# Relation-weight high/low split in the relational message phase, done in column blocks on the scalar and vector engines

A Trainium2 kernel in raw Bass, reviewed for correctness before it was run.

## The reference

~~~python
import numpy as np
import jax
import jax.numpy as jnp
def _softmax(x, axis=-1):
    return jax.nn.softmax(x, axis=axis)
def _gelu(x):
    return jax.nn.gelu(x, approximate=True)
def _silu(x):
    return jax.nn.silu(x)
def _sigmoid(x):
    return jax.nn.sigmoid(x)
def _layernorm(x, axis=-1, eps=1e-05):
    m = jnp.mean(x, axis=axis, keepdims=True)
    v = jnp.var(x, axis=axis, keepdims=True)
    return (x - m) / jnp.sqrt(v + eps)
def _scatter_add(tgt, idx, src, axis=0):
    return tgt.at[idx].add(src)
def _segment_sum(src, seg, n):
    return jax.ops.segment_sum(src, seg, n)
kernel_name = 'mk_gnn_preln_d2_gnn_r8_dc8ca7'
def setup_inputs(seed: int=0):
    np.random.seed(seed)
    _w = jnp.asarray
    def _rec_inputs():
        import jax
        import jax.numpy as jnp
        _gk = jax.random.key(seed)
        x = -0.0001126 + 1 * jax.random.normal(jax.random.fold_in(_gk, 1), (1250, 768), jnp.float32)
        src = jax.random.randint(jax.random.fold_in(_gk, 2), (20000,), 0, 1250, jnp.int32)
        dst = jnp.minimum((1250 * jax.random.uniform(jax.random.fold_in(_gk, 3), (20000,)) ** 2.0).astype(jnp.int32), 9999)
        _o = jnp.argsort(dst, stable=True)
        src = src[_o]
        dst = dst[_o]
        edge_type_34 = jax.random.randint(jax.random.fold_in(_gk, 12), (20000,), 0, 34, jnp.int32)
        return (x, src, dst, edge_type_34)
    x, src, dst, edge_type_34 = _rec_inputs()
    def _L0_gnn_setup():
        import jax, jax.numpy as jnp
        import numpy as np
        N_NODES = 1250
        NEG_SLOPE = 0.2
        EPS = 1e-16
        def gat_layer(x, W, att_src, att_dst, bias, src, dst, heads, out_ch, concat):
            n = x.shape[0]
            h = (x @ W.T).reshape(n, heads, out_ch)
            a_src = jnp.einsum('nhc,hc->nh', h, att_src)
            a_dst = jnp.einsum('nhc,hc->nh', h, att_dst)
            e = a_src[src] + a_dst[dst]
            e = jax.nn.leaky_relu(e, NEG_SLOPE)
            m = jax.ops.segment_max(e, dst, num_segments=n)
            ex = jnp.exp(e - m[dst])
            denom = jax.ops.segment_sum(ex, dst, num_segments=n)
            alpha = ex / (denom[dst] + EPS)
            msg = alpha[:, :, None] * h[src]
            out = jax.ops.segment_sum(msg, dst, num_segments=n)
            if concat:
                out = out.reshape(n, heads * out_ch)
            else:
                out = out.mean(axis=1)
            return out + bias
        key = jax.random.key(seed)
        ks = jax.random.split(key, 12)
        x = jax.random.normal(ks[0], (N_NODES, 768), dtype=jnp.float32)
        edge_index = jax.random.randint(ks[1], (2, 20000), 0, N_NODES, dtype=jnp.int64)
        s1 = 1.0 / np.sqrt(768.0)
        W1 = jax.random.normal(ks[2], (8 * 128, 768), dtype=jnp.float32) * s1
        att_src1 = jax.random.normal(ks[3], (8, 128), dtype=jnp.float32) * (1.0 / np.sqrt(128.0))
        att_dst1 = jax.random.normal(ks[4], (8, 128), dtype=jnp.float32) * (1.0 / np.sqrt(128.0))
        b1 = jnp.zeros((8 * 128,), dtype=jnp.float32)
        s2 = 1.0 / np.sqrt(1024.0)
        W2 = jax.random.normal(ks[5], (1 * 768, 1024), dtype=jnp.float32) * s2
        att_src2 = jax.random.normal(ks[6], (1, 768), dtype=jnp.float32) * (1.0 / np.sqrt(768.0))
        att_dst2 = jax.random.normal(ks[7], (1, 768), dtype=jnp.float32) * (1.0 / np.sqrt(768.0))
        b2 = jnp.zeros((768,), dtype=jnp.float32)
        return {'x': x, 'edge_index': edge_index, 'W1': W1, 'att_src1': att_src1, 'att_dst1': att_dst1, 'b1': b1, 'W2': W2, 'att_src2': att_src2, 'att_dst2': att_dst2, 'b2': b2}
    _L0_gnn_all = _L0_gnn_setup()
    _L0_gnn_in = {k: v for k, v in _L0_gnn_all.items() if k in ('W1', 'att_src1', 'att_dst1', 'b1', 'W2', 'att_src2', 'att_dst2', 'b2')}
    del _L0_gnn_all
    def _L1_gnn_setup():
        import jax, jax.numpy as jnp
        import numpy as np
        N_NODES = 1250
        N_EDGES = 12500
        N_REL = 34
        DIM = 768
        def _graph_encoder(x, edge_index, edge_type, W_rel, W_root, b_rgcn, W_gcn, b_gcn):
            n = x.shape[0]
            src, dst = (edge_index[0], edge_index[1])
            ones = jnp.ones((src.shape[0],), dtype=x.dtype)
            seg = edge_type * n + dst
            agg = jax.ops.segment_sum(x[src], seg, num_segments=N_REL * n)
            cnt = jax.ops.segment_sum(ones, seg, num_segments=N_REL * n)
            mean = agg.reshape(N_REL, n, -1) / jnp.maximum(cnt, 1.0).reshape(N_REL, n, 1)
            h1 = jnp.einsum('rni,rio->no', mean, W_rel) + x @ W_root + b_rgcn
            xw = h1 @ W_gcn
            deg = jax.ops.segment_sum(ones, dst, num_segments=n) + 1.0
            dinv = jax.lax.rsqrt(deg)
            norm = dinv[src] * dinv[dst]
            out = jax.ops.segment_sum(xw[src] * norm[:, None], dst, num_segments=n)
            out = out + xw * (dinv * dinv)[:, None]
            return out + b_gcn
        key = jax.random.key(seed)
        ks = jax.random.split(key, 6)
        scale = 1.0 / np.sqrt(DIM)
        x = jax.random.normal(ks[0], (N_NODES, DIM), dtype=jnp.float32)
        edge_index = jax.random.randint(ks[1], (2, N_EDGES), 0, N_NODES, dtype=jnp.int32)
        edge_type = jax.random.randint(ks[2], (N_EDGES,), 0, N_REL, dtype=jnp.int32)
        W_rel = jax.random.normal(ks[3], (N_REL, DIM, DIM), dtype=jnp.float32) * scale
        W_root = jax.random.normal(ks[4], (DIM, DIM), dtype=jnp.float32) * scale
        b_rgcn = jnp.zeros((DIM,), dtype=jnp.float32)
        W_gcn = jax.random.normal(ks[5], (DIM, DIM), dtype=jnp.float32) * scale
        b_gcn = jnp.zeros((DIM,), dtype=jnp.float32)
        return {'x': x, 'edge_index': edge_index, 'edge_type': edge_type, 'W_rel': W_rel, 'W_root': W_root, 'b_rgcn': b_rgcn, 'W_gcn': W_gcn, 'b_gcn': b_gcn}
    _L1_gnn_all = _L1_gnn_setup()
    _L1_gnn_in = {k: v for k, v in _L1_gnn_all.items() if k in ('W_rel', 'W_root', 'b_rgcn', 'W_gcn', 'b_gcn')}
    del _L1_gnn_all
    return {'x': x, 'src': src, 'dst': dst, 'edge_type_34': edge_type_34, 'L0_gnn_W1': _L0_gnn_in['W1'], 'L0_gnn_att_src1': _L0_gnn_in['att_src1'], 'L0_gnn_att_dst1': _L0_gnn_in['att_dst1'], 'L0_gnn_b1': _L0_gnn_in['b1'], 'L0_gnn_W2': _L0_gnn_in['W2'], 'L0_gnn_att_src2': _L0_gnn_in['att_src2'], 'L0_gnn_att_dst2': _L0_gnn_in['att_dst2'], 'L0_gnn_b2': _L0_gnn_in['b2'], 'L1_gnn_W_rel': _L1_gnn_in['W_rel'], 'L1_gnn_W_root': _L1_gnn_in['W_root'], 'L1_gnn_b_rgcn': _L1_gnn_in['b_rgcn'], 'L1_gnn_W_gcn': _L1_gnn_in['W_gcn'], 'L1_gnn_b_gcn': _L1_gnn_in['b_gcn']}
def reference(x, src, dst, edge_type_34, L0_gnn_W1, L0_gnn_att_src1, L0_gnn_att_dst1, L0_gnn_b1, L0_gnn_W2, L0_gnn_att_src2, L0_gnn_att_dst2, L0_gnn_b2, L1_gnn_W_rel, L1_gnn_W_root, L1_gnn_b_rgcn, L1_gnn_W_gcn, L1_gnn_b_gcn):
    import jax
    import jax.numpy as jnp
    def _L0_gnn_ref(x, edge_index, W1, att_src1, att_dst1, b1, W2, att_src2, att_dst2, b2):
        import jax, jax.numpy as jnp
        import numpy as np
        N_NODES = 1250
        NEG_SLOPE = 0.2
        EPS = 1e-16
        def gat_layer(x, W, att_src, att_dst, bias, src, dst, heads, out_ch, concat):
            n = x.shape[0]
            h = (x @ W.T).reshape(n, heads, out_ch)
            a_src = jnp.einsum('nhc,hc->nh', h, att_src)
            a_dst = jnp.einsum('nhc,hc->nh', h, att_dst)
            e = a_src[src] + a_dst[dst]
            e = jax.nn.leaky_relu(e, NEG_SLOPE)
            m = jax.ops.segment_max(e, dst, num_segments=n)
            ex = jnp.exp(e - m[dst])
            denom = jax.ops.segment_sum(ex, dst, num_segments=n)
            alpha = ex / (denom[dst] + EPS)
            msg = alpha[:, :, None] * h[src]
            out = jax.ops.segment_sum(msg, dst, num_segments=n)
            if concat:
                out = out.reshape(n, heads * out_ch)
            else:
                out = out.mean(axis=1)
            return out + bias
        src, dst = (edge_index[0], edge_index[1])
        h = gat_layer(x, W1, att_src1, att_dst1, b1, src, dst, heads=8, out_ch=128, concat=True)
        h = jax.nn.relu(h)
        out = gat_layer(h, W2, att_src2, att_dst2, b2, src, dst, heads=1, out_ch=768, concat=True)
        return out
    def _L1_gnn_ref(x, edge_index, edge_type, W_rel, W_root, b_rgcn, W_gcn, b_gcn):
        import jax, jax.numpy as jnp
        import numpy as np
        N_NODES = 1250
        N_EDGES = 12500
        N_REL = 34
        DIM = 768
        def _graph_encoder(x, edge_index, edge_type, W_rel, W_root, b_rgcn, W_gcn, b_gcn):
            n = x.shape[0]
            src, dst = (edge_index[0], edge_index[1])
            ones = jnp.ones((src.shape[0],), dtype=x.dtype)
            seg = edge_type * n + dst
            agg = jax.ops.segment_sum(x[src], seg, num_segments=N_REL * n)
            cnt = jax.ops.segment_sum(ones, seg, num_segments=N_REL * n)
            mean = agg.reshape(N_REL, n, -1) / jnp.maximum(cnt, 1.0).reshape(N_REL, n, 1)
            h1 = jnp.einsum('rni,rio->no', mean, W_rel) + x @ W_root + b_rgcn
            xw = h1 @ W_gcn
            deg = jax.ops.segment_sum(ones, dst, num_segments=n) + 1.0
            dinv = jax.lax.rsqrt(deg)
            norm = dinv[src] * dinv[dst]
            out = jax.ops.segment_sum(xw[src] * norm[:, None], dst, num_segments=n)
            out = out + xw * (dinv * dinv)[:, None]
            return out + b_gcn
        return _graph_encoder(x, edge_index, edge_type, W_rel, W_root, b_rgcn, W_gcn, b_gcn)
    edge_index = jnp.stack([src, dst])
    h = jnp.maximum(_layernorm(x, axis=-1), 0.0)
    x = x + _L0_gnn_ref(h, edge_index, L0_gnn_W1, L0_gnn_att_src1, L0_gnn_att_dst1, L0_gnn_b1, L0_gnn_W2, L0_gnn_att_src2, L0_gnn_att_dst2, L0_gnn_b2)
    h = jnp.maximum(_layernorm(x, axis=-1), 0.0)
    x = x + _L1_gnn_ref(h, edge_index, edge_type_34, L1_gnn_W_rel, L1_gnn_W_root, L1_gnn_b_rgcn, L1_gnn_W_gcn, L1_gnn_b_gcn)
    return x
_drawn_inputs = setup_inputs
def setup_inputs(seed=0):
    import zlib
    import numpy as np
    out = dict(_drawn_inputs(seed))
    spreads = {'L0_gnn_b1': (0.0, 0.1),
     'L0_gnn_b2': (0.0, 0.1),
     'L1_gnn_b_rgcn': (0.0, 0.1),
     'L1_gnn_b_gcn': (0.0, 0.1)}
    factors = {'L0_gnn_att_src1': 3.465,
     'L0_gnn_att_dst1': 8.0,
     'L0_gnn_att_src2': 8.0,
     'L0_gnn_att_dst2': 8.0}
    for name, (base, spread) in spreads.items():
        noise = np.random.default_rng([zlib.crc32(name.encode()), seed]).standard_normal(out[name].shape)
        drawn = base * np.exp(spread * noise) if base else spread * noise
        out[name] = jnp.asarray(drawn.astype(out[name].dtype))
    for name, factor in factors.items():
        out[name] = (out[name] * factor).astype(out[name].dtype)
    return out
~~~

## The kernel before

This version passed the check below.

Parts that the change does not touch are left out, as marked.

~~~python
import concourse.bass as bass
from concourse import mybir
from contextlib import ExitStack
P = 128
NODES = 1250
DIM = 768
EDGES = 20000
HEADS, HEAD_DIM = 8, 128
RELATIONS = 34
NEG_SLOPE = 0.2
SOFTMAX_EPS = 1e-16
LN_EPS = 1e-5
NEGATIVE = -1e30
BIG = 3e38
NT = -(-NODES // P)
LAST = NODES - (NT - 1) * P
NP = NT * P
KD = DIM // P
HID = HEADS * HEAD_DIM
KH = HID // P
HCOLS = HEAD_DIM + 1
EP, EC = 125, EDGES // 125
REL_TILES = (EDGES - RELATIONS) // P + 1 + RELATIONS
REL_TILES += REL_TILES % 2
REL_ROOM = -(-(REL_TILES + 1) // 16) * 16
SB = 8
GT = 4
GROUPS = (EDGES - NT) // (GT * P) + 1 + NT
GROUPS += GROUPS % 2
DST_TILES = GROUPS * GT
F_SRC, F_DLOC, F_REL, F_SLOT, FIELDS = 0, 1, 2, 3, 4
R_SRC, R_FLAT, RFIELDS = 0, 1, 2
CC = NP + RELATIONS
def gnn_kernel(nc, x, src, dst, etype, W1, as1, ad1, b1, W2, as2, ad2, b2,
# ... lines 35 to 37 left out
    ALU, ACT, AX = mybir.AluOpType, mybir.ActivationFunctionType, mybir.AxisListType
    ds = bass.ds
    def dram(name, shape, dt=f32):
        return nc.dram_tensor(name, shape, dt, kind="Internal").ap()
# ... lines 42 to 57 left out
    with top:
        def holder(stack):
            def sb(name, shape, dt=f32):
                return stack.enter_context(nc.sbuf_tensor(name, shape, dt))
            return sb
        def sem(name):
            return top.enter_context(nc.semaphore(name))
        keep = holder(top)
        PS = top.enter_context(nc.psum_tensor("PS", [P, 8, 512], f32))
# ... lines 67 to 155 left out
        def project_act(act, pj, xT, move=None):
            for j in range(NT):
# ... lines 158 to 160 left out
                if move is None:
                    nc.scalar.copy(xT[:, j % 2, 0:pj.k, :].rearrange("p k n -> p (k n)"),
                                   banks(0, pj.k * P)).then_inc(pj.moved, 1)
                else:
                    move(j).then_inc(pj.moved, 1)
        with ExitStack() as st:
# ... lines 167 to 170 left out
            attc = sb("attc", [P, HEADS, 2])
            w1T = sb("w1T", [P, KD, HID + 2 * HEADS])
            h0T = sb("h0T", [P, 2, KD, P])
            stats = sb("stats", [P, NT, 2, 6])
            mv = sb("mv", [P, NT, 2])
# ... lines 176 to 186 left out
            s_uvT, s_uve, s_uvo, s_pad = (sem(n) for n in ("uv_turned", "uv_moved", "uv_out", "x_pad"))
            pj = Projection("w1", KD, [512, 512, 2 * HEADS])
            with ExitStack() as st2:
                sb2 = holder(st2)
# ... lines 191 to 210 left out
                with nc.Block() as block:
# ... lines 212 to 247 left out
                    def _(act):
                        act.wait_ge(s_const, 3)
                        act.wait_ge(s_w1, 16)
                        for g in range(2 * KD):
                            act.wait_ge(s_w1t, g + 1)
                            nc.scalar.copy(w1T[:, g // 2, 512 * (g % 2):512 * (g % 2) + 512],
                                           banks(g % 2, 512)).then_inc(s_w1e, 1)
                        act.wait_ge(s_wa, 1)
                        nc.scalar.copy(w1T[:, :, HID:], banks(2, 16 * KD).rearrange("p (k c) -> p k c", k=KD)).then_inc(s_w1e, 1)
                        act.wait_ge(s_mv, 1)
                        nc.scalar.activation(rstd[:, :], mv[:, :, 1], ACT.Sqrt, bias=eps_ln[:, :]).then_inc(s_sd, 1)
# ... lines 259 to 263 left out
                        for c in range(2):
                            act.wait_ge(s_uvT, c + 1)
                            nc.scalar.copy(rows_sb[:, c, :], banks(c, P)[:80, :]).then_inc(s_uve, 1)
                    @block.vector
                    def _(dve):
# ... lines 269 to 289 left out
                        def places(n, key, nb, unit_shift, least, pos):
# ... lines 291 to 296 left out
                            link(v.tensor_copy(before[:EP, 1:nb], r[:, 0:nb - 1, EC - 1]))
                            v.tensor_tensor(tot[:EP, 0:nb], r[:, :, EC - 1], before[:EP, 0:nb], ALU.subtract).then_inc(s_tot, 1)
                            dve.wait_ge(s_pref, n + 1)
                            b = 3 + n
# ... lines 301 to 305 left out
                            link(v.tensor_tensor_scan(base[:, 0:nb], tiles[:, 0:nb], tiles[:, 0:nb], 0.0, ALU.add, ALU.max))
                            link(v.tensor_tensor(base[:, 0:nb], base[:, 0:nb], tiles[:, 0:nb], ALU.subtract))
                            link(v.scalar_tensor_tensor(off[:EP, 0:nb], base[:EP, 0:nb], float(2 ** unit_shift),
                                                        banks(b, 64)[:EP, 0:nb], ALU.mult, ALU.add))
                            link(v.scalar_tensor_tensor(off[:EP, 0:nb], off[:EP, 0:nb], -1.0, before[:EP, 0:nb],
                                                        ALU.add, ALU.subtract))
                            link(v.tensor_tensor(r, r, off[:EP, 0:nb].unsqueeze(2).to_broadcast([EP, nb, EC]), ALU.add))
                            link(v.tensor_tensor(h, h, r, ALU.mult))
# ... lines 314 to 353 left out
                    def _(pe):
                        pe.wait_ge(s_const, 4)
                        pe.wait_ge(s_w1, 16)
                        for g in range(2 * KD):
                            if g >= 2:
                                pe.wait_ge(s_w1e, g - 1)
# ... lines 360 to 364 left out
                        pe.wait_ge(s_att, 32)
                        for k in range(KD):
                            for h in range(HEADS):
                                last = nc.tensor.matmul(banks(2, 96)[:, k * 16 + 2 * h:k * 16 + 2 * h + 2],
                                                        w1[:, h, k * P:(k + 1) * P], attc[:, h, :], start=True, stop=True)
                        last.then_inc(s_wa, 1)
                        for n, nb in enumerate((RELATIONS, NT)):
                            pe.wait_ge(s_tot, n + 1)
                            nc.tensor.matmul(banks(3 + n, 64)[:EP, 0:nb], tri[:EP, :EP], tot[:EP, 0:nb], start=True, stop=True)
                            nc.tensor.matmul(banks(3 + n, 128)[:, 64:64 + nb], ones[:EP, :], tot[:EP, 0:nb],
                                             start=True, stop=True).then_inc(s_pref, 1)
                        pe.wait_ge(s_w1e, 2 * KD + 1)
                        pe.wait_ge(s_pos, 1)
                        project_pe(pe, pj, lambda j: x_sb[:, j, :], (s_h0, lambda j: j + 1), h0T, w1T)
# ... lines 379 to 383 left out
        CT = holder(counts_life)("CT", [P, NT, NP])
        with ExitStack() as st:
            sb = holder(st)
            C = sb("C", [P, NT, CC])
            with ExitStack() as st2:
# ... lines 389 to 401 left out
                with nc.Block() as block:
                    @block.sync
                    def _(sp):
# ... lines 405 to 408 left out
                        for half in range(2):
                            sp.wait_ge(s_sc2[half], 8 * EC)
                        with nc.allow_non_contiguous_dma(reason="a slot list by partitions"):
                            sp.dma_start(rtab[:, :, :], rel_table.rearrange("(t p) o -> p t o", p=P)).then_inc(s_rt, 16)
                        sp.wait_ge(s_rt, 16)
# ... lines 414 to 417 left out
                    def _(act):
                        act.wait_ge(s_deg, 1)
                        nc.scalar.activation(deg[:, :], deg[:, :], ACT.Sqrt).then_inc(s_sd2, 1)
                        for k in range(NT):
                            act.wait_ge(s_cT, k + 1)
                            nc.scalar.copy(CT[:, k, :], banks(3 * (k % 2), NP)).then_inc(s_cTe, 1)
                    @block.vector
                    def _(dve):
# ... lines 426 to 480 left out
        SLOTS = 5
        with ExitStack() as st:
# ... lines 483 to 486 left out
            M = sb("M", [P, HEADS, NT])
# ... lines 488 to 502 left out
            with nc.Block() as block:
# ... lines 504 to 556 left out
                def _(act):
                    act.wait_ge(s_MT, 1)
                    nc.scalar.copy(m_sb[:, :], banks(0, P)[:80, :]).then_inc(s_Me, 1)
                    with act.Fori(0, HEADS // 2) as i:
                        for g in range(2):
# ... lines 562 to 575 left out
                def _(dve):
# ... lines 577 to 593 left out
                    with dve.Fori(0, HEADS // 2) as i:
                        for g in range(2):
                            h = i * 2 + g
                            dve.wait_ge(s_vm[g], i * 32 + 32)
                            v.scalar_tensor_tensor(rows_m[:, g, :], rows_v[:, g, :], NEG_SLOPE, rows_m[:, g, :],
                                                   ALU.mult, ALU.subtract).then_inc(s_rm, 1)
                            dve.wait_ge(s_rm, h + 1)
                            def shift(k):
# ... lines 602 to 645 left out
        with ExitStack() as st:
            sb = holder(st)
            w2 = sb("w2", [P, KD, HID])
            att2 = sb("att2", [P, KD, 2])
            w2T = sb("w2T", [P, KH, DIM + 2])
            b1c = sb("b1c", [P, KH])
# ... lines 652 to 658 left out
            with nc.Block() as block:
# ... lines 660 to 674 left out
                def _(act):
                    for g in range(2 * KH):
                        act.wait_ge(s_w2t, g + 1)
                        nc.scalar.copy(w2T[:, g // 2, 384 * (g % 2):384 * (g % 2) + 384], banks(g % 2, 384)).then_inc(s_w2e, 1)
                    act.wait_ge(s_wa2, 1)
                    nc.scalar.copy(w2T[:, :, DIM:], banks(2, 2 * KH).rearrange("p (k c) -> p k c", k=KH)).then_inc(s_w2e, 1)
                    act.wait_ge(s_p2, 48)
                    def relu_bias(j):
# ... lines 683 to 687 left out
                    act.wait_ge(s_uT2, 1)
                    nc.scalar.copy(rows2[:, :], banks(0, P)[:2 * NT, :]).then_inc(s_ue2, 1)
                @block.vector
                def _(dve):
# ... lines 692 to 698 left out
                def _(pe):
# ... lines 700 to 709 left out
                    for k in range(KH):
                        for o in range(KD):
                            last = nc.tensor.matmul(banks(2, 16)[:, 2 * k:2 * k + 2], w2[:, o, k * P:(k + 1) * P], att2[:, o, :],
                                                    start=(o == 0), stop=(o == KD - 1))
                    last.then_inc(s_wa2, 1)
                    pe.wait_ge(s_w2e, 2 * KH + 1)
# ... lines 716 to 720 left out
        with ExitStack() as st:
# ... lines 722 to 737 left out
            with nc.Block() as block:
# ... lines 739 to 758 left out
                def _(act):
                    act.wait_ge(s_M2T, 1)
                    nc.scalar.copy(m2_sb[:, :], banks(0, P)[:NT, :]).then_inc(s_M2e, 1)
                    act.wait_ge(s_ra, 32)
                    for k in range(NT):
# ... lines 764 to 769 left out
                def _(dve):
                    v = nc.vector
                    link = chain(dve)
                    dve.wait_ge(s_ra, 16)
                    for j in range(NT):
                        link(v.tensor_tensor_reduce(out=pr[:, 0, :], in0=mask[:, j, :], in1=row_a[:, :], scale=1.0,
                                                    scalar=NEGATIVE, op0=ALU.add, op1=ALU.max, accum_out=M2[:, j:j + 1]))
                    v.tensor_scalar(u2p[:, :], uv2[:, 0, :], 1.0 - NEG_SLOPE, None, ALU.mult)
                    v.tensor_scalar(u2n[:, :], uv2[:, 0, :], NEG_SLOPE, None, ALU.mult)
                    link(v.scalar_tensor_tensor(M2[:, :], M2[:, :], NEGATIVE / 2, M2[:, :], ALU.is_gt, ALU.mult))
                    link(v.tensor_tensor(M2[:, :], M2[:, :], uv2[:, 1, :], ALU.add))
                    link(v.tensor_scalar(Mz2[:, :], M2[:, :], NEG_SLOPE, None, ALU.mult))
                    v.tensor_tensor(Mz2[:, :], Mz2[:, :], M2[:, :], ALU.max).then_inc(s_M2, 1)
                    dve.wait_ge(s_rm, 16)
                    dve.wait_ge(s_ra, 32)
                    link(v.scalar_tensor_tensor(row_m[:, :], row_a[:, :], NEG_SLOPE, row_m[:, :], ALU.mult, ALU.subtract))
                    def shift(k):
                        dve.wait_ge(s_pre2, k + 1)
                        v.scalar_tensor_tensor(pr[:, k, :], pr[:, k, :], u2n[:, k:k + 1], row_m[:, :], ALU.add, ALU.add).then_inc(s_sub2, 1)
                    shift(0)
                    for k in range(NT):
                        if k + 1 < NT:
                            shift(k + 1)
                        dve.wait_ge(s_exp2, k + 1)
                        v.scalar_tensor_tensor(pr[:, k, :], pr[:, k, :], BIG, CT[:, k, :], ALU.min, ALU.mult).then_inc(s_mul2, 1)
                    dve.wait_ge(s_x2, 32)
                    dve.wait_ge(s_b2, 16)
                    for j in range(NT):
                        last = v.tensor_tensor(x2[:, j, :], x2[:, j, :], b2row[:, :], ALU.add)
                    link(last)
                    for j in range(NT):
                        o = banks(2 * (j % 4), DIM + 1)
                        dve.wait_ge(s_mm2, j + 1)
                        link(v.tensor_scalar(rden2[:, j:j + 1], o[:, DIM:], SOFTMAX_EPS, None, ALU.add))
                        link(v.reciprocal(rden2[:, j:j + 1], rden2[:, j:j + 1]))
                        v.scalar_tensor_tensor(x2[:, j, :], o[:, 0:DIM], rden2[:, j:j + 1], x2[:, j, :], ALU.mult, ALU.add).then_inc(s_tk2, 1)
                @block.tensor
                def _(pe):
                    pe.wait_ge(s_M2, 1)
                    nc.tensor.transpose(banks(0, P)[:NT, :], Mz2[:, :], ident[:, :]).then_inc(s_M2T, 1)
                    pe.wait_ge(s_M2e, 1)
                    for j in range(NT):
                        if j >= 4:
                            pe.wait_ge(s_tk2, j - 3)
                        for k in range(NT):
                            if j == 0:
                                pe.wait_ge(s_mul2, k + 1)
                            for a, w in ((0, 512), (512, DIM + 1 - 512)):
                                last = nc.tensor.matmul(banks(2 * (j % 4), 1024)[:, a:a + w], pr[:, k, j * P:(j + 1) * P],
                                                        hB[:, k, a:a + w], start=(k == 0), stop=(k == NT - 1))
                        last.then_inc(s_mm2, 1)
        counts_life.close()
        with ExitStack() as st:
            sb = holder(st)
            hR = sb("hR", [P, NT, DIM])
            wr = sb("wr", [P, KD, DIM])
            hT = sb("hT", [P, 2, KD, P])
            brow = sb("brow", [P, DIM])
            stats2 = sb("stats2", [P, NT, 2, 6])
            mv2 = sb("mv2", [P, NT, 2])
            rstd2 = sb("rstd2", [P, NT])
            nmr2 = sb("nmr2", [P, NT])
            s_wr, s_br, s_mvb, s_sdb, s_lnb, s_hb, s_ho = (sem(n) for n in (
                "wroot_in", "brgcn_in", "ln2_stats", "ln2_sd", "ln2_scale", "h_ready", "h_out"))
            pj3 = Projection("wroot", KD, [512, 256])
            with nc.Block() as block:
                @block.sync
                def _(sp):
                    sp.dma_start(wr[:, :, :], Wroot.rearrange("(k p) o -> p k o", p=P)).then_inc(s_wr, 16)
                    sp.dma_start(brow[:, :], vector_row(brg, DIM)).then_inc(s_br, 16)
                    for j in range(NT):
                        sp.wait_ge(s_hb, j + 1)
                        sp.dma_start(h_dram[j * P:(j + 1) * P, :], hR[:, j, :]).then_inc(s_ho, 16)
                    sp.wait_ge(s_ho, 16 * NT)
                @block.scalar
                def _(act):
                    act.wait_ge(s_mvb, 1)
                    nc.scalar.activation(rstd2[:, :], mv2[:, :, 1], ACT.Sqrt, bias=eps_ln[:, :]).then_inc(s_sdb, 1)
                    act.wait_ge(s_lnb, 1)
                    for j in range(NT):
                        nc.scalar.activation(hR[:, j, :], x2[:, j, :], ACT.Relu, bias=nmr2[:, j:j + 1],
                                             scale=rstd2[:, j:j + 1]).then_inc(s_hb, 1)
                    project_act(act, pj3, hT)
                @block.vector
                def _(dve):
                    v = nc.vector
                    link = chain(dve)
                    for j in range(NT):
                        for c in range(2):
                            last = v.bn_stats(stats2[:, j, c, :], x2[:, j, c * 384:(c + 1) * 384])
                    link(last)
                    for j in range(NT):
                        last = v.bn_aggr(mv2[:, j, :], stats2[:, j, :, :].rearrange("p a b -> p (a b)"))
                    last.then_inc(s_mvb, 1)
                    dve.wait_ge(s_sdb, 1)
                    link(v.reciprocal(rstd2[:, :], rstd2[:, :]))
                    dve.wait_ge(s_mvb, 1)
                    v.scalar_tensor_tensor(nmr2[:, :], mv2[:, :, 0], -1.0, rstd2[:, :], ALU.mult, ALU.mult).then_inc(s_lnb, 1)
                    dve.wait_ge(s_br, 16)
                    for j in range(NT):
                        dve.wait_ge(pj3.multiplied, j + 1)
                        v.tensor_tensor(acc[:, j, :], banks(2 + 3 * (j % 2), DIM), brow[:, :], ALU.add).then_inc(pj3.taken, 1)
                @block.tensor
                def _(pe):
                    pe.wait_ge(s_wr, 16)
                    project_pe(pe, pj3, lambda j: hR[:, j, :], (s_hb, lambda j: j + 1), hT, wr)
        with ExitStack() as st:
            sb = holder(st)
            wraw = sb("wraw", [P, KD, DIM])
            whi = sb("whi", [P, 2, KD, DIM], f32r)
            wlo = sb("wlo", [P, 2, KD, DIM], f32r)
            gx = sb("gx", [P, 2, DIM])
            ghi = sb("ghi", [P, 2, KD, P], f32r)
            glo = sb("glo", [P, 2, KD, P], f32r)
            mo = sb("mo", [P, 2, DIM])
            gidx = sb("gidx", [P, 2, 1], i32)
            s_w, s_idx, s_tn, s_tm, s_tl, s_mt, s_mo, s_whi, s_wlo = (sem(n) for n in (
                "wrel_in", "src_staged", "edges_turned", "edges_hi", "edges_lo", "messages_done", "messages_moved",
                "wrel_hi", "wrel_lo"))
            s_gx = [sem(f"edges_in{u}") for u in range(2)]
            s_ms = [sem(f"messages_stored{u}") for u in range(2)]
            TL = REL_TILES
            with nc.Block() as block:
                def pairs(eng):
                    return eng.value_load(n_rel_tiles[0:1, 0:1], min_val=1, max_val=TL)
                @block.sync
                def _(sp):
                    wv = Wrel.rearrange("r (k p) o -> p r k o", p=P)
                    sp.dma_start(wraw[:, :, :], wv[:, 0, :, :]).then_inc(s_w, 16)
                    with sp.Fori(1, RELATIONS) as r:
                        sp.wait_ge(s_wlo, r)
                        sp.sem_inc(s_go_sp, 1)
                        sp.dma_start(wraw[:, :, :], wv[:, ds(r, 1), :, :].rearrange("p o k n -> p (o k) n")).then_inc(s_w, 16)
                    sp.wait_ge(s_w, 16 * RELATIONS)
                @block.gpsimd
                def _(pool):
                    def gather(t, n, u):
                        pool.wait_ge(s_tn, n)
                        nc.gpsimd.tensor_copy(gidx[:, u, :], rtab[:, ds(t, 1), R_SRC]).then_inc(s_idx, 1)
                        pool.wait_ge(s_idx, n)
                        pool.sem_inc(s_go, 1)
                        pool.indirect_dma_start(gx[:, u, :], None, h_dram,
                                                bass.IndirectOffsetOnAxis(gidx[:, u, :], 0)).then_inc(s_gx[u], 16)
                    tiles = pairs(pool)
                    gather(0, 1, 0)
                    with pool.Fori(0, TL // 2) as i:
                        with pool.If(i * 2 < tiles):
                            gather(i * 2 + 1, i * 2 + 2, 1)
                            gather(i * 2 + 2, i * 2 + 3, 0)
                @block.scalar
                def _(act):
                    mv_ = msg_dram.rearrange("(t p) o -> t p o", p=P)
                    def move(t, u):
                        act.wait_ge(s_tn, t + 3)
                        act.wait_ge(s_mt, t + 1)
                        nc.scalar.copy(ghi[:, u, :, :].rearrange("p k n -> p (k n)"), banks(6 * u, DIM)).then_inc(s_tm, 1)
                    def split(r, slot):
                        act.wait_ge(s_w, r * 16 + 16)
                        nc.scalar.copy(whi[:, slot, :, :].rearrange("p o k n -> p (o k n)"),
                                       wraw[:, :, :].rearrange("p k n -> p (k n)")).then_inc(s_whi, 1)
                    def store(t, u, waits=True):
                        if waits:
                            act.wait_ge(s_mo, t + 3)
                        act.dma_start(mv_[ds(t, 1), :, :].rearrange("o p n -> (o p) n"), mo[:, u, :]).then_inc(s_ms[u], 16)
                    tiles = pairs(act)
                    move(0, 0)
                    split(0, ds(0, 1))
                    with act.Fori(0, TL // 2) as i:
                        with act.If(i * 2 < tiles):
                            for u in range(2):
                                move(i * 2 + (u + 1), (u + 1) % 2)
                                nxt = act.value_load(next_rel[0:1, ds(i * 2 + u, 1)], min_val=0, max_val=RELATIONS - 1)
                                with act.If(nxt > 0):
                                    act.wait_ge(s_mt, i * 2 + (u + 2))
                                    split(nxt, ds(act.snap(nxt % 2), 1))
                                store(i * 2 + u, u)
                        with act.If(i * 2 >= tiles):
                            for u in range(2):
                                store(i * 2 + u, u, waits=False)
                    for u in range(2):
                        act.wait_ge(s_ms[u], 8 * TL)
                @block.vector
                def _(dve):
                    v = nc.vector
                    def rest(t, u):
                        dve.wait_ge(s_tm, t + 1)
                        v.tensor_tensor(glo[:, u, :, :].rearrange("p k n -> p (k n)"), banks(6 * u, DIM),
                                        ghi[:, u, :, :].rearrange("p k n -> p (k n)").bitcast(f32), ALU.subtract).then_inc(s_tl, 1)
                    def split(r, slot):
                        dve.wait_ge(s_whi, r + 1)
                        v.tensor_tensor(wlo[:, slot, :, :].rearrange("p o k n -> p (o k n)"), wraw[:, :, :].rearrange("p k n -> p (k n)"),
                                        whi[:, slot, :, :].rearrange("p o k n -> p (o k n)").bitcast(f32), ALU.subtract).then_inc(s_wlo, 1)
                    def take(t, u):
                        dve.wait_ge(s_mt, t + 3)
                        v.tensor_scalar(mo[:, u, :], banks(2 + 2 * u, DIM), weight[:, ds(t, 1)], None, ALU.mult).then_inc(s_mo, 1)
                    tiles = pairs(dve)
                    rest(0, 0)
                    split(0, ds(0, 1))
                    with dve.Fori(0, TL // 2) as i:
                        with dve.If(i * 2 < tiles):
                            for u in range(2):
                                rest(i * 2 + (u + 1), (u + 1) % 2)
                                nxt = dve.value_load(next_rel[0:1, ds(i * 2 + u, 1)], min_val=0, max_val=RELATIONS - 1)
                                with dve.If(nxt > 0):
                                    split(nxt, ds(dve.snap(nxt % 2), 1))
                                with dve.If(i > 0):
                                    dve.wait_ge(s_ms[u], i * 16)
                                    dve.sem_inc(s_go_sp, 1)
                                take(i * 2 + u, u)
                @block.tensor
                def _(pe):
                    for s in (s_tn, s_tl, s_mt, s_mo):
                        pe.sem_inc(s, 2)
                    def turn(t, n, u):
                        pe.wait_ge(s_gx[u], n)
                        pe.wait_ge(s_tl, t + 1)
                        for k in range(KD):
                            last = nc.tensor.transpose(banks(6 * u, DIM)[:, k * P:(k + 1) * P], gx[:, u, k * P:(k + 1) * P], ident[:, :])
                        last.then_inc(s_tn, 1)
                    def multiply(t, u):
                        r = pe.value_load(tile_rel[0:1, ds(t, 1)], min_val=0, max_val=RELATIONS - 1)
                        pe.wait_ge(s_wlo, r + 1)
                        slot = pe.snap(r % 2)
                        pe.wait_ge(s_tl, t + 3)
                        pe.wait_ge(s_mo, t + 1)
                        for k in range(KD):
                            for n, (g, w_) in enumerate(((ghi, whi), (ghi, wlo), (glo, whi))):
                                for a, w in ((0, 512), (512, 256)):
                                    last = nc.tensor.matmul(banks(2 + 2 * u, DIM)[:, a:a + w], g[:, u, k, :],
                                                            w_[:, ds(slot, 1), k, a:a + w].rearrange("p o n -> p (o n)"),
                                                            start=(k == 0 and n == 0), stop=(k == KD - 1 and n == 2))
                        last.then_inc(s_mt, 1)
                    tiles = pairs(pe)
                    turn(0, 16, 0)
                    with pe.Fori(0, TL // 2) as i:
                        with pe.If(i * 2 < tiles):
                            turn(i * 2 + 1, i * 16 + 16, 1)
                            multiply(i * 2, 0)
                            turn(i * 2 + 2, i * 16 + 32, 0)
                            multiply(i * 2 + 1, 1)
        with ExitStack() as st:
            sb = holder(st)
            RING = 2 * GT
            mg = sb("mg", [P, RING, DIM])
            mhi = sb("mhi", [P, GT, DIM], f32r)
            mlo = sb("mlo", [P, GT, DIM], f32r)
            hotd = sb("hotd", [P, GT, P], f32r)
            midx = sb("midx", [P, RING, 1], i32)
            s_mg = [sem(f"messages_in{u}") for u in range(RING)]
            s_ix, s_mh, s_ml, s_us, s_ad = (sem(n) for n in (
                "slots_staged", "messages_hi", "messages_lo", "messages_used", "sum_added"))
            with nc.Block() as block:
                def pairs(eng):
                    return eng.value_load(n_groups[0:1, 0:1], min_val=0, max_val=GROUPS)
                @block.gpsimd
                def _(pool):
                    groups = pairs(pool)
                    with pool.Fori(0, GROUPS // 2) as i:
                        with pool.If(i * 2 < groups):
                            for u in range(RING):
                                t = i * RING + u
                                pool.wait_ge(s_ml, t + 1)
                                nc.gpsimd.tensor_copy(midx[:, u, :], etab[:, ds(t, 1), F_SLOT]).then_inc(s_ix, 1)
                                pool.wait_ge(s_ix, t + 1)
                                pool.sem_inc(s_go, 1)
                                pool.indirect_dma_start(mg[:, u, :], None, msg_dram,
                                                        bass.IndirectOffsetOnAxis(midx[:, u, :], 0)).then_inc(s_mg[u], 16)
                @block.scalar
                def _(act):
                    groups = pairs(act)
                    with act.Fori(0, GROUPS // 2) as i:
                        with act.If(i * 2 < groups):
                            for u in range(RING):
                                act.wait_ge(s_mg[u], i * 16 + 16)
                                act.wait_ge(s_us, i * RING + (u + 1))
                                nc.scalar.copy(mhi[:, u % GT, :], mg[:, u, :]).then_inc(s_mh, 1)
                @block.vector
                def _(dve):
                    v = nc.vector
                    groups = pairs(dve)
                    with dve.Fori(0, GROUPS // 2) as i:
                        with dve.If(i * 2 < groups):
                            for u in range(RING):
                                t = i * RING + u
                                dve.wait_ge(s_us, t + 1)
                                v.tensor_scalar(hotd[:, u % GT, :], iota16[:, 0:P], etab[:, ds(t, 1), F_DLOC], None, ALU.is_equal)
                                dve.wait_ge(s_mh, t + 1)
                                v.tensor_tensor(mlo[:, u % GT, :], mg[:, u, :], mhi[:, u % GT, :].bitcast(f32), ALU.subtract).then_inc(s_ml, 1)
                            for g in range(2):
                                at = dve.value_load(group_tile[0:1, ds(i * 2 + g, 1)], min_val=0, max_val=NT - 1)
                                dve.wait_ge(s_us, i * RING + (GT * (g + 1) + GT))
                                dve.wait_ge(s_ad, i * 2 + (g + 2))
                                a = acc[:, ds(at, 1), :].rearrange("p o c -> p (o c)")
                                v.tensor_tensor(a, a, banks(2 * g, DIM), ALU.add).then_inc(s_ad, 1)
                @block.tensor
                def _(pe):
                    pe.sem_inc(s_us, GT)
                    pe.sem_inc(s_ml, RING)
                    pe.sem_inc(s_ad, 2)
                    groups = pairs(pe)
                    with pe.Fori(0, GROUPS // 2) as i:
                        with pe.If(i * 2 < groups):
                            for g in range(2):
                                pe.wait_ge(s_ad, i * 2 + (g + 1))
                                for q in range(GT):
                                    pe.wait_ge(s_ml, i * RING + (g * GT + q + 1) + RING)
                                    for part in (mhi, mlo):
                                        for a, w in ((0, 512), (512, 256)):
                                            last = nc.tensor.matmul(banks(2 * g, DIM)[:, a:a + w], hotd[:, q, :], part[:, q, a:a + w],
                                                                    start=(q == 0 and part is mhi), stop=(q == GT - 1 and part is mlo))
                                    last.then_inc(s_us, 1)
        with ExitStack() as st:
            sb = holder(st)
            wg = sb("wg", [P, KD, DIM])
            cT = sb("cT", [P, 2, KD, P])
            Y = sb("Y", [P, NT, DIM])
            CT = sb("CT_again", [P, NT, NP])
            s_cti = sem("ct_again_in")
            bgrow = sb("bgrow", [P, DIM])
            s_wg, s_bg, s_acc, s_self, s_res, s_ys, s_fm, s_fo, s_st = (sem(n) for n in (
                "wgcn_in", "bgcn_in", "h1_ready", "self_edges", "residual", "scaled", "sums_done", "rows_ready", "out_stored"))
            pj4 = Projection("wgcn", KD, [512, 256])
            with nc.Block() as block:
                @block.sync
                def _(sp):
                    sp.dma_start(wg[:, :, :], Wgcn.rearrange("(k p) o -> p k o", p=P)).then_inc(s_wg, 16)
                    sp.dma_start(bgrow[:, :], vector_row(bgcn, DIM)).then_inc(s_bg, 16)
                    sp.dma_start(CT[:, :, :].rearrange("p k d -> p (k d)"), ct_dram).then_inc(s_cti, 16)
                    for j in range(NT):
                        n = P if j < NT - 1 else LAST
                        sp.wait_ge(s_fo, j + 1)
                        sp.dma_start(out[j * P:j * P + n, :], x2[:n, j, :]).then_inc(s_st, 16)
                    sp.wait_ge(s_st, 16 * NT)
                @block.scalar
                def _(act):
                    project_act(act, pj4, cT)
                @block.vector
                def _(dve):
                    v = nc.vector
                    dve.wait_ge(s_bg, 16)
                    for j in range(NT):
                        v.tensor_tensor(x2[:, j, :], x2[:, j, :], bgrow[:, :], ALU.add).then_inc(s_res, 1)
                    for j in range(NT):
                        dve.wait_ge(pj4.multiplied, j + 1)
                        v.tensor_scalar(Y[:, j, :], banks(2 + 3 * (j % 2), DIM), dinv[:, j:j + 1], None, ALU.mult).then_inc(pj4.taken, 1)
                    dve.wait_ge(s_cti, 16)
                    for k in range(NT):
# ... lines 1117 to 1136 left out
_INS = ['x', 'src', 'dst', 'edge_type_34', 'L0_gnn_W1', 'L0_gnn_att_src1', 'L0_gnn_att_dst1', 'L0_gnn_b1',
        'L0_gnn_W2', 'L0_gnn_att_src2', 'L0_gnn_att_dst2', 'L0_gnn_b2', 'L1_gnn_W_rel', 'L1_gnn_W_root',
        'L1_gnn_b_rgcn', 'L1_gnn_W_gcn', 'L1_gnn_b_gcn']
def kernel(**inputs):
# ... lines 1141 to 1146 left out
    for name in _INS:
        a = _np.ascontiguousarray(inputs[name])
        arrays[f"in_{name}_dram"] = a
        args.append(nc.dram_tensor(f"in_{name}_dram", a.shape, _mybir.dt.from_np(a.dtype), kind="ExternalInput").ap())
    args.append(nc.dram_tensor("out_0_dram", (NODES, DIM), _mybir.dt.float32, kind="ExternalOutput").ap())
# ... lines 1152 to 1155 left out
~~~

## The change

The relational phase splits each relation's float32 weight matrix into a rounded high part `whi` and a remainder `wlo`, both float32r, so that three matmuls recover near-float32 products. The scalar engine now makes the high part in three blocks of two `KD` rows each and signals every block. The vector engine subtracts each block as soon as its high part is ready, so the two engines overlap within one relation. `s_wlo` still rises once per relation, when the whole remainder is done.

~~~diff
--- before.py
+++ after.py
@@ -924,10 +924,11 @@
                         act.wait_ge(s_mt, t + 1)
                         nc.scalar.copy(ghi[:, u, :, :].rearrange("p k n -> p (k n)"), banks(6 * u, DIM)).then_inc(s_tm, 1)
                     def split(r, slot):
                         act.wait_ge(s_w, r * 16 + 16)
-                        nc.scalar.copy(whi[:, slot, :, :].rearrange("p o k n -> p (o k n)"),
-                                       wraw[:, :, :].rearrange("p k n -> p (k n)")).then_inc(s_whi, 1)
+                        for k in range(0, KD, 2):
+                            nc.scalar.copy(whi[:, slot, k:k + 2, :].rearrange("p o k n -> p (o k n)"),
+                                           wraw[:, k:k + 2, :].rearrange("p k n -> p (k n)")).then_inc(s_whi, 1)
                     def store(t, u, waits=True):
                         if waits:
                             act.wait_ge(s_mo, t + 3)
                         act.dma_start(mv_[ds(t, 1), :, :].rearrange("o p n -> (o p) n"), mo[:, u, :]).then_inc(s_ms[u], 16)
@@ -955,11 +956,14 @@
                         dve.wait_ge(s_tm, t + 1)
                         v.tensor_tensor(glo[:, u, :, :].rearrange("p k n -> p (k n)"), banks(6 * u, DIM),
                                         ghi[:, u, :, :].rearrange("p k n -> p (k n)").bitcast(f32), ALU.subtract).then_inc(s_tl, 1)
                     def split(r, slot):
-                        dve.wait_ge(s_whi, r + 1)
-                        v.tensor_tensor(wlo[:, slot, :, :].rearrange("p o k n -> p (o k n)"), wraw[:, :, :].rearrange("p k n -> p (k n)"),
-                                        whi[:, slot, :, :].rearrange("p o k n -> p (o k n)").bitcast(f32), ALU.subtract).then_inc(s_wlo, 1)
+                        for k in range(0, KD, 2):
+                            dve.wait_ge(s_whi, r * (KD // 2) + (k // 2 + 1))
+                            last = v.tensor_tensor(wlo[:, slot, k:k + 2, :].rearrange("p o k n -> p (o k n)"),
+                                                   wraw[:, k:k + 2, :].rearrange("p k n -> p (k n)"),
+                                                   whi[:, slot, k:k + 2, :].rearrange("p o k n -> p (o k n)").bitcast(f32), ALU.subtract)
+                        last.then_inc(s_wlo, 1)
                     def take(t, u):
                         dve.wait_ge(s_mt, t + 3)
                         v.tensor_scalar(mo[:, u, :], banks(2 + 2 * u, DIM), weight[:, ds(t, 1)], None, ALU.mult).then_inc(s_mo, 1)
                     tiles = pairs(dve)
~~~

## The check

The check is the build for the chip, then a run in the instruction-level simulator with its race detector on. The run must end, and the outputs must be finite and agree with the reference within bounds. The ways it can end:

A. it passes
B. a data race: two accesses to the same memory (SBUF, PSUM or DRAM) that nothing orders, a PSUM bank conflict among them
C. a semaphore race: a wait that different increments can meet, or an increment or clear that is not ordered with a wait and can change what the wait sees
D. deadlock or hang: instructions wait on each other for ever, whether the build finds the cycle, the simulator stops, or the run times out
E. NaN or inf turns up in an output or on the way
F. wrong values: finite, but they differ from the reference by more than the check allows
G. a read of memory that was never written or still holds another tile's data, or an access out of bounds
H. the build refuses the kernel: no space, an operand or instruction that the hardware rules do not allow, or a check of the builder such as low-precision accumulation
I. the chip stops the program with an error

## The review, before the run

**Counts on `s_whi`.** `KD` is 768 / 128 = 6, so `range(0, KD, 2)` gives k = 0, 2, 4 on both engines. The scalar engine adds 3 per relation. The vector engine waits for `r * (KD // 2) + (k // 2 + 1)`, which is 3r+1, 3r+2, 3r+3. For r = 0 that is 1, 2, 3; for r = 33 it is 100, 101, 102, and the final total is 34 × 3 = 102. The old scheme already relied on one split per relation in ascending order: `s_whi, r + 1` and `s_w, r * 16 + 16` both need it. Only the scalar engine increments `s_whi`, and only this split waits on it, so no old-scale wait is left behind.

**Counts on `s_wlo`.** `last.then_inc(s_wlo, 1)` stands after the loop, so the count stays one per relation. It matches `sp.wait_ge(s_wlo, r)` and `pe.wait_ge(s_wlo, r + 1)`.

**Unsignalled vector writes.** The first two subtractions carry no increment. TensorE reads their `wlo` blocks on the strength of the third. The final phase of the passing version does the same: `hotd` is written without an increment, a wait follows, and only the later `mlo` instruction raises `s_ml`, yet TensorE reads `hotd` after `s_ml`. The Trainium skill's VectorE page warns about an unguarded same-engine read-after-write; no block here reads another block's result.

**`wraw` reuse.** The DMA for relation r waits for `s_wlo >= r`. By then the last subtraction of r-1 has run behind `s_whi >= 3r`, so all three scalar reads and all three vector reads are over. In the other direction, the scalar engine waits for `s_w` before its first block, and the vector engine inherits that through `s_whi`.

**`whi` and `wlo` slot reuse.** `act.wait_ge(s_mt, i * 2 + (u + 2))` still precedes the first block. With `s_mt` starting at 2, it means tile t-1 has finished. The vector engine's first `wlo` write waits for 3r+1, which can only follow that scalar wait. No block can reach a slot TensorE still reads for relation r-2. TensorE's reads of the new `whi` are ordered by `s_whi` to `s_wlo`.

**Overlap inside one relation.** The scalar engine may write rows 2:4 of `whi` while the vector engine reads rows 0:2. Each block is 1536 contiguous elements per partition, so the ranges are disjoint. Both engines only read `wraw`.

**Deadlock.** Within one relation the scalar split never waits on the vector split, and its three copies run straight through. The vector engine's position relative to `rest` and `take` is unchanged, so no new edge closes a cycle.

**Shapes and views.** This place deserves the least trust. `whi[:, slot, k:k + 2, :]` is [128, 1, 2, 768] with steps 4608, 768, 1 in the free dimensions. Folding `(o k n)` joins a size-1 dimension whose step 4608 is not 2 × 768 = 1536. A strict contiguity test would refuse it. However, `w_[:, ds(slot, 1), k, a:a + w].rearrange("p o n -> p (o n)")` already folds a size-1 dimension of step 4608 over 512 or 256 elements and builds. Rows k and n are exactly contiguous. All operands are [128, 1536], and the bitcast keeps four bytes.

**Register expressions.** `r * 3` is a multiply by a non-power of two; the visible wait expressions elsewhere scale by powers of two. The vector engine already scales loaded registers by odd factors for addresses, as in `acc[:, ds(at, 1), :]` with row 768. `nxt` is freshly loaded for each `u`, and its expressions are built inside its own `If`. Three waits add little beside the final phase's eight-way unroll.

**Numerics and initialisation.** The same elementwise copy and subtraction run over blocks 0:2, 2:4 and 4:6, covering all six rows. Values are unchanged, and both operands of a subtraction are fully written before it starts. PSUM banks and their accumulation flags are untouched.

Chances: A 93%, B 2%, C 1%, D 1%, E 0.3%, F 0.7%, G 0.5%, H 1.3%, I 0.2%.

Forecast: A

## The result

The version passed the check.

## Which parts matter

Each of these was run through the same check:

- the change without its part at lines 928 to 929 (from `nc.scalar.copy(whi[:, slot, :, :].rearrange("p o k n -> p (o k n)"),`) of the kernel before: deadlocked ("DeadlockException: Deadlock detected! / simulate(): machine quiescent with 7 timeline(s) still parked — deadlock: /   core 0 I-4409: parked on SemWait { wait: SyncWait { sync_type: semaphore, id: 223, ant_name: Some("wrel_lo"), wait_mode: sem_ge_reg, wait_value: None, wait_reg: Some("SP_SP___fori_4403_i_snap_4406") }, receive_overhead_ns: 0 }")
- the change without its part at lines 959 to 961 (from `dve.wait_ge(s_whi, r + 1)`) of the kernel before: failed with a data race ("RaceCondition: Single-core race (core 0) / READ(whi) without proper synchronization with prior op WRITE(whi) which is Activation instruction #351, but this READ is only synchronized with Activation instructions through #350. / Prior Instruction I-4497 : ACT TensorCopy out=[dt.float32r@whi_set+1536:[[9216, 128], [1, 1536]]] in=[dt.float32@wraw_set+1536:[[4608, 128], [1, 1536]]]  update:S[wrel_hi]++1")

## Why

The change raises the rate of one counter and moves every wait on it to the new rate.

**The counter `s_whi`.** `KD` is 6, so `range(0, KD, 2)` runs three times on each engine. The scalar engine raises `s_whi` three times per relation. The vector engine waits for `r * (KD // 2) + (k // 2 + 1)`, which is 1, 2, 3 for relation 0 and 100, 101, 102 for relation 33. The total after 34 relations is 102, so each wait is met by the copy of its own block.

The two ablations break this agreement in opposite directions.

**Scalar part left out.** One increment per relation remains, against waits at the rate of three.
- The vector engine's `split(0, ds(0, 1))` passes its wait for 1 and then needs 2. The `s_wlo` increment stands after that loop, so it is never issued.
- The next increment of `s_whi` must come from the scalar engine's second split, behind `act.wait_ge(s_w, r * 16 + 16)`, which is 32 for r = 1.
- That count needs the sync engine's second load of `wraw`, behind `sp.wait_ge(s_wlo, r)` with r = 1.

The sync engine waits for the vector engine, the vector engine for the scalar engine's second split, and that split for the sync engine. The run deadlocked, and the printed waiter is the sync engine on `wrel_lo`. The message does not print the wait value or where the scalar engine stopped.

**Vector part left out.** Three increments per relation meet a wait for `r + 1`. For relation 0 the first block's increment satisfies it, and the subtraction then reads all of `whi`. The race detector names the write at `whi_set+1536`. In a partition row of 2 × 6 × 768 = 9216 elements that offset is rows 2:4 of slot 0, the second block. The read was synchronized only through Activation instruction #350, while the write is #351. A wait kept at the old count no longer stands for the whole relation once production is finer.

**The folded view.** The review trusted `whi[:, slot, k:k + 2, :]` folded over `(o k n)` least, because of its size-1 dimension. The race message prints that copy's output as `[[9216, 128], [1, 1536]]` and its input at `wraw_set+1536`. The view is one run of 1536 elements, at the same row offset on both sides.

**`s_wlo` and the reuse of `wraw`.** `last.then_inc(s_wlo, 1)` stays outside the loop, so `s_wlo` rises once per relation. The reload of `wraw` waits for it, after all three subtractions and hence all three copies. Placing the increment inside the loop would let `sp.wait_ge(s_wlo, r)` pass after one block and reload `wraw` while later blocks still need it. That slip was not run.

**`wlo` on TensorE.** Only the third subtraction signals. TensorE waits on `pe.wait_ge(s_wlo, r + 1)` and reads all three blocks. The race detector accepted the two unsignalled writes ahead of the signalled one on the same queue.

**Slot reuse.** `act.wait_ge(s_mt, i * 2 + (u + 2))` still stands before the first block, and the vector engine's first write to the slot follows that block's `s_whi`. That this wait covers every reader of the old contents depends on how `next_rel` is filled, which is left out above. The change does not touch it.

**Numerics.** Copy and subtraction are elementwise, and the blocks 0:2, 2:4 and 4:6 cover all six rows. The output comparison passed.

The evidence does not settle whether the split saves time. No timing is shown.

## On a chip

The first two subtractions carry no increment, so a chip run must confirm that their writes to `wlo` have landed when the third one signals TensorE. The Trainium skill's "VectorE: DVE Perf Modes" says the pipeline drain between Vector instructions is not a data-visibility fence, but its stale reads were by the next operation on the same engine; here a whole 1536-element subtraction lies between the last unsignalled write and the signal. Any gain in speed is also open; nothing shown times it.

## The review in hindsight

The forecast was right. The deciding step was the count: "The scalar engine adds 3 per relation. The vector engine waits for `r * (KD // 2) + (k // 2 + 1)`", worked out to 102 on both sides. The two ablations confirm that this agreement carries the change, since either half alone fails.

The doubt about folding `whi[:, slot, k:k + 2, :]` was closed soundly by pointing to `w_[:, ds(slot, 1), k, a:a + w]`, which already folds a size-1 dimension and builds. The access pattern in the race message agrees.

Two small slips did not affect the result. "Odd factors" is wrong for a row of 768, which is 3 × 256: even, though not a power of two. The phase with `hotd` and `mlo` is called final, but the `wgcn` phase follows it.

The statement that "No block can reach a slot TensorE still reads for relation r-2" also leans on the contents of `next_rel`, which the review did not name as an assumption. That dependence is the same in the version before.

## What to carry to other kernels

When one signalled instruction is cut into several that each signal, recompute every wait on its semaphore at the new rate, and check the first relation and the final total with numbers. Too few increments for the waits deadlocked here; too many let a whole-buffer read start after the first block, which was a race. Keep the increment that frees a shared buffer after the last block, at its old rate, when its other waiters still count whole items.
